# A change to a kernel

A Trainium2 kernel in raw Bass. Each change is traced through the code before it is run; then its result is given, and at the end why.

## The inputs

The reference program's inputs, by name, type and shape:

~~~text
L0_attn_x: float32 [8, 1024, 128]
L0_attn_ln_w: float32 [128]
L0_attn_ln_b: float32 [128]
L0_attn_in_proj_w: float32 [128, 800]
L0_attn_conv_w: float32 [512, 4]
L0_attn_conv_b: float32 [512]
L0_attn_dt_bias: float32 [32]
L0_attn_A_log: float32 [32]
L0_attn_D_skip: float32 [32]
L0_attn_rms_w: float32 [256]
L0_attn_out_proj_w: float32 [256, 128]
L0_attn_mlp_w1: float32 [128, 512]
L0_attn_mlp_b1: float32 [512]
L0_attn_mlp_w2: float32 [512, 128]
L0_attn_mlp_b2: float32 [128]
L0_ffn_Wr: float32 [128, 8]
L0_ffn_br: float32 [8]
L0_ffn_W1: float32 [8, 128, 512]
L0_ffn_b1: float32 [8, 512]
L0_ffn_W2: float32 [8, 512, 128]
L0_ffn_b2: float32 [8, 128]
~~~

## The kernel

This version passes the check below. Parts that the changes do not touch are left out, as marked.

~~~python
from contextlib import ExitStack
import concourse.bass as bass
from concourse import mybir
F32 = mybir.dt.float32
BF16 = mybir.dt.bfloat16
I32 = mybir.dt.int32
U32 = mybir.dt.uint32
ALU = mybir.AluOpType
ACT = mybir.ActivationFunctionType
AX = mybir.AxisListType
P = 128
SEQS, LEN, D = 8, 1024, 128
STEPS = LEN // P
TILES = SEQS * STEPS
TOKENS = SEQS * LEN
# ... lines 16 to 20 left out
CHUNK = 64
# ... lines 22 to 30 left out
COLS = SLOTS // P
FILLS = 2 * TOKENS // (8 * P)
ROWLEN = D + 2
STEEP = 2.0 ** 100
FAR = 65536.0
def need(eng, sem, t, back=0):
    value = t + 1 - back
    if not isinstance(value, int) or value > 0:
        eng.wait_ge(sem, value)
carrier = [None]
def need_apart(eng, sem, t, back=0):
    need(eng, sem, t, back)
# ... lines 43 to 60 left out
def build(nc, x, ln_w, ln_b, in_proj_w, conv_w, conv_b, dt_bias, A_log, D_skip, rms_w, out_proj_w,
          mlp_w1, mlp_b1, mlp_w2, mlp_b2, Wr, br, W1, b1, W2, b2, out):
    table = nc.dram_tensor("token_rows", (TOKENS, ROWLEN), F32, kind="Internal").ap()
    choice = nc.dram_tensor("choice_rows", (2 * TOKENS, D), F32, kind="Internal").ap()
    decays = nc.dram_tensor("decay_rows", (2, P, TILES * HEADS), F32, kind="Internal").ap()
    with ExitStack() as ctx:
        ctx.enter_context(nc.allow_non_contiguous_dma(reason="columns of a few hundred biases, one element a partition"))
        def sb(name, shape, dt=F32):
            return ctx.enter_context(nc.sbuf_tensor(name, shape, dt))
        stage_sems = []
        carrier[0] = nc.alloc_semaphore(name="carrier")
        def sem(name):
            s = nc.alloc_semaphore(name=name)
            stage_sems.append(s)
            return s
# ... lines 76 to 83 left out
        eps = sb("eps", [P, 1])
# ... lines 85 to 107 left out
        is_other, is_first = (sb(n, [P, COLS]) for n in ("is_other", "is_first"))
# ... lines 109 to 111 left out
        x1 = arena[:, 0:TILES * D].rearrange("p (t d) -> p t d", d=D)
        arena2 = sb("arena2", [P, TILES * ROWLEN])
# ... lines 114 to 116 left out
        arena3 = sb("arena3", [P, TILES * D])
# ... lines 118 to 125 left out
        with ExitStack() as st:
            st.callback(stage_over)
            def sbt(name, shape, dt=F32):
                return st.enter_context(nc.sbuf_tensor(name, shape, dt))
            def pst(name, shape):
                return st.enter_context(nc.psum_tensor(name, shape, F32))
            ONACT = 2
            QUARTERS = STEPS // 2
            QT = TILES // QUARTERS
# ... lines 135 to 137 left out
            xall = sbt("n_x", [P, TILES, D])
            hn = sbt("n_hn", [P, 2, SEQS, D])
            hc = sbt("n_hc", [P, SEQS - ONACT, D])
            stats = sbt("n_stats", [P, TILES, 6])
            sd2, scale2, sd1, shift2 = (sbt("n_" + n, [P, TILES]) for n in ("sd2", "scale2", "sd1", "shift2"))
# ... lines 143 to 154 left out
            s_x = [sem(f"n_x{g}") for g in range(STEPS)]
            (loaded, s_first, s_zrow, s_mask, s_ident, s_ones, s_masks, s_eps, s_stat, s_agg, s_root, s_sc, s_sh, s_hna, s_hc, s_hnp,
             s_turn, s_aff, s_halo, s_raw, s_raws, s_back, s_rawr, s_min, s_exp, s_ln, s_a, s_neg, s_dt, s_da, s_pc, s_post, s_pre,
             s_pg, s_gap, s_fin, s_all, s_fold) = (
                 sem("n_" + n) for n in (
                     "loaded", "first", "zrow", "mask", "ident", "ones", "masks", "eps", "stat", "agg", "root", "sc", "sh", "hna", "hc",
# ... lines 161 to 163 left out
            block = st.enter_context(nc.Block())
            def group(g):
                return slice(SEQS * g, SEQS * (g + 1))
# ... lines 167 to 171 left out
            def _(sp):
                for g in range(STEPS):
                    sp.dma_start(xall[:, group(g), :], x_v[g]).then_inc(s_x[g], 16)
# ... lines 175 to 187 left out
                assert len(loads) == LOADS
                for dst, src in loads:
                    sp.dma_start(dst, src).then_inc(loaded, 16)
                zeros = choice.rearrange("(n p r) d -> n p (r d)", p=P, r=8)
                sp.wait_ge(s_zrow, 1)
                for n in range(2 * TOKENS // (8 * P)):
                    sp.dma_start(zeros[n], zrow[:, :]).then_inc(filled, 16)
                sp.wait_ge(loaded, 16 * LOADS)
                need(sp, s_dt, QUARTERS - 1)
                sp.dma_start(decays[0], flat_all(dt)).then_inc(spilled, 16)
                need(sp, s_da, QUARTERS - 1)
                sp.dma_start(decays[1], flat_all(da)).then_inc(spilled, 16)
            @block.gpsimd
            def _(g_):
                g_.memset(ones[:, :], 1.0).then_inc(s_ones, 1)
                g_.memset(eps[:, :], EPS).then_inc(s_eps, 1)
# ... lines 204 to 209 left out
                g_.memset(xT[:, 0:SEQS, 0:HALO], 0.0).then_inc(s_halo, 1)
                n = 6
                g_.wait_ge(s_mask, n)
                def keep(ap, base, step, chan, cmp=ALU.is_ge, fill=0.0):
                    nonlocal n
                    g_.affine_select(out=ap, in_=ap, compare_op=cmp, fill=fill, base=base,
                                     pattern=[[step, ap.shape[-1]]], channel_multiplier=chan).then_inc(s_mask, 1)
# ... lines 217 to 220 left out
                for q in range(4):
                    part = centre[:, 32 * q:32 * q + 32]
                    if q % 2:
                        keep(part, 32 * q, 1, -1)
                        keep(part, -32 * q, 0, 1)
                    else:
                        keep(part, -32 * q - 1, -1, 1)
                        keep(part, 32 * q + 31, 0, -1)
                g_.sem_inc(s_masks, 1)
                def apply(g):
                    t = slice(SEQS * g + ONACT, SEQS * (g + 1))
                    wide = [P, SEQS - ONACT, D]
# ... lines 233 to 238 left out
                    g_.tensor_tensor(hn[:, g % 2, ONACT:SEQS, :], hc[:, :, :], scale2[:, t].unsqueeze(2).broadcast_to(wide),
# ... lines 240 to 243 left out
                for g in range(STEPS):
# ... lines 245 to 247 left out
                for c in range(P // CHUNK):
                    part = causal[:, CHUNK * c:CHUNK * (c + 1)]
                    keep(part, CHUNK * c, 1, -1)
                    keep(part, -CHUNK * c, 0, 1)
                halo(STEPS - 3)
                halo(STEPS - 2)
            @block.tensor
            def _(pe):
# ... lines 256 to 258 left out
                def turn(g):
# ... lines 260 to 262 left out
                    for b in range(SEQS):
# ... lines 264 to 279 left out
                def sums(q):
                    need(pe, s_da, q)
                    if q >= 2:
                        need(pe, s_aff, STEPS - 1)
                    pe.matmul(pC[q], centre[:, :], flat(da, q), start=True, stop=True).then_inc(s_pc, 1)
                def gaps(h):
                    c0, c1, c2 = 2 * QC * h, 2 * QC * h + QC, 2 * QC * h + 2 * QC
                    da_all = flat_all(da)
                    def rows_of(r, a0, a1, bank, at, first):
                        r = slice(32 * r, 32 * (r + 1))
# ... lines 290 to 309 left out
                for g in range(STEPS):
# ... lines 311 to 327 left out
            def _(a):
# ... lines 329 to 333 left out
                assert len(first) == FIRST
# ... lines 335 to 337 left out
                a.activation(warm[:, :], eps[:, :], ACT.Sqrt, bias=eps2[:, 0:1])
                def root(g):
                    need(a, s_agg, g)
                    a.activation(sd2[:, group(g)], mv[:, group(g), 1], ACT.Sqrt, bias=eps2[:, 0:1], scale=1.0 + EPS).then_inc(s_root, 1)
                def apply(g):
                    need(a, s_sh, g)
                    need(a, s_turn, g, 2)
                    for b in range(ONACT):
                        t = SEQS * g + b
                        i = a.activation(hn[:, g % 2, b, :], xall[:, t, :], ACT.Identity, bias=shift2[:, t:t + 1], scale=scale2[:, t:t + 1])
                    i.then_inc(s_hna, 1)
                def affine(g):
                    need(a, s_turn, g)
                    for h in range(2):
                        t = SEQS * g + 4 * h
                        i = a.activation(xT[:, t:t + 4, HALO:XBLK], pT[g % 2][:, h, :].rearrange("p (t c) -> p t c", c=P),
                                         ACT.Identity, bias=lnb[:, 0:1], scale=lnw[:, 0:1])
# ... lines 355 to 362 left out
                def ln(q):
                    need(a, s_exp, q)
                    a.activation(flat(work, q), flat(work, q), ACT.Ln, bias=1.0).then_inc(s_ln, 1)
                def powers(q):
                    need(a, s_pc, q)
                    a.activation(flat(pre, q), pC[q], ACT.Exp, scale=-1.0).then_inc(s_pre, 1)
                    a.activation(flat(post, q), pC[q], ACT.Exp).then_inc(s_post, 1)
                for g in range(STEPS):
# ... lines 371 to 379 left out
                apply(STEPS - 1)
                affine(STEPS - 2)
                kept(QUARTERS - 2)
                a.activation(sd1[:, :], mv[:, :, 1], ACT.Sqrt, bias=eps[:, 0:1]).then_inc(s_root, 1)
# ... lines 384 to 386 left out
                affine(STEPS - 1)
# ... lines 388 to 399 left out
            def _(v):
                def statistics(g):
                    v.wait_ge(s_x[g], 16)
                    for b in range(SEQS):
                        i = v.bn_stats(stats[:, SEQS * g + b, :], xall[:, SEQS * g + b, :])
                    i.then_inc(s_stat, 1)
                def moments(g):
                    need(v, s_stat, g)
                    for b in range(SEQS):
                        i = v.bn_aggr(mv[:, SEQS * g + b, :], stats[:, SEQS * g + b, :])
                    i.then_inc(s_agg, 1)
                def invert(g):
                    need(v, s_root, g)
                    v.reciprocal(scale2[:, group(g)], sd2[:, group(g)]).then_inc(s_sc, 1)
                def shift(g):
                    need(v, s_sc, g)
                    need(v, s_agg, g)
                    v.scalar_tensor_tensor(out=shift2[:, group(g)], in0=mv[:, group(g), 0], scalar=-1.0, in1=scale2[:, group(g)],
                                           op0=ALU.mult, op1=ALU.mult).then_inc(s_sh, 1)
# ... lines 419 to 436 left out
                for g in range(STEPS):
# ... lines 438 to 441 left out
                    if g >= 1:
                        shift(g - 1)
# ... lines 444 to 448 left out
                invert(STEPS - 1)
                shift(STEPS - 1)
# ... lines 451 to 453 left out
                need(v, s_root, STEPS)
                v.reciprocal(rstd[:, :], sd1[:, :]).then_inc(s_all, 1)
# ... lines 456 to 469 left out
        with ExitStack() as st:
            st.callback(stage_over)
            G2 = 2
            PAIRS = TILES // G2
            W = G2 * P
            WI = G2 * INNER
            BACK = SEQS // G2
            def sbt(name, shape, dt=F32):
                return st.enter_context(nc.sbuf_tensor(name, shape, dt))
            def pst(name, shape=[P, 512]):
                return st.enter_context(nc.psum_tensor(name, shape, F32))
# ... lines 481 to 488 left out
            state = sbt("s_state", [P, SEQS, INNER])
# ... lines 490 to 505 left out
            (s_z0, s_ptx, s_ptb, s_xt, s_bt, s_bs, s_cs, s_pg, s_gm, s_xa, s_dx, s_ps, s_sa, s_ua, s_sb, s_st, s_py, s_y1,
             s_y2, s_pz, s_zs, s_yg, s_sq, s_pyt, s_yt, s_po, s_o) = (sem("s_" + n) for n in (
                 "zero", "ptx", "ptb", "xt", "bt", "bs", "cs", "pg", "gm", "xa", "dx", "ps", "sa", "ua", "sb", "st", "py", "y1",
                 "y2", "pz", "zs", "yg", "sq", "pyt", "yt", "po", "o"))
            s_u, s_tap0, s_tap1, s_tap2, s_tap3 = ([sem(f"s_{n}{m}") for m in range(4)] for n in ("u", "ta", "tb", "tc", "td"))
            s_tap = [s_tap0, s_tap1, s_tap2, s_tap3]
            s_far, s_ext, s_inv, s_all, s_row = (sem("s_" + n) for n in ("far", "ext", "inv", "all", "row"))
            s_xf, s_mr, s_mm = (sem("s_" + n) for n in ("xfirst", "mr", "mm"))
            block = st.enter_context(nc.Block())
# ... lines 515 to 531 left out
            def _(sp):
                sp.dma_start(x_first[:, :, :], x.rearrange("b (s p) d -> s p b d", p=P)[0]).then_inc(s_xf, 16)
            @block.gpsimd
            def _(g):
                def carry_a(p):
                    need(g, s_py, p, 3)
                    need(g, s_ua, p, 3)
                    need(g, s_st, p, BACK)
                    g.tensor_tensor(heads(sa[:, p % 3, :]), heads(mine(p)), spread(gapA, p), ALU.mult).then_inc(s_sa, 1)
                def scale(p):
# ... lines 542 to 563 left out
                staged([(1, carry_a), (1, scale), (3, gated), (1, skip)])
            @block.tensor
            def _(pe):
# ... lines 567 to 589 left out
                def gram(p):
# ... lines 591 to 593 left out
                    for t in range(G2):
                        r = slice(P * t, P * (t + 1))
# ... lines 596 to 602 left out
                def states(p):
                    need(pe, s_bt, p)
                    need(pe, s_xa, p)
                    need(pe, s_st, p, 1)
                    for t in range(G2):
                        for c in range(2):
                            r = slice(CHUNK * c, CHUNK * (c + 1))
# ... lines 610 to 612 left out
                def outputs(p):
                    need(pe, s_gm, p)
                    need(pe, s_y1, p, 1)
                    for t in range(G2):
                        n = slice(INNER * t, INNER * (t + 1))
# ... lines 618 to 621 left out
                    for t in range(G2):
                        n = slice(INNER * t, INNER * (t + 1))
                        for c, carried in enumerate((sa[:, p % 3, n], sB[:, p % 2, n])):
                            r = slice(CHUNK * c, CHUNK * (c + 1))
# ... lines 626 to 647 left out
            def _(a):
                def first_tap(m):
                    def stage(p):
# ... lines 651 to 658 left out
                        a.activation(by_tile(cv[:, p % 2, m, :]), columns(m)[:, :, 0:P], ACT.Identity,
                                     bias=tap_b[:, m:m + 1], scale=tap_w[:, m, 0:1]).then_inc(s_tap[0][m], 1)
# ... lines 661 to 696 left out
                def residual_first(p):
# ... lines 698 to 703 left out
                    for i in range(2):
                        t = 2 * q + i
                        a.activation(res[:, q, i, :], x_first[:, t, :], ACT.Identity, bias=minus_m[:, t:t + 1], scale=rstd[:, t:t + 1])
# ... lines 707 to 709 left out
            def _(v):
# ... lines 711 to 732 left out
                def add_b(p):
                    need(v, s_sb, p)
                    v.tensor_tensor(mine(p), sB[:, p % 2, :], pS[1][:, 0:WI], ALU.add).then_inc(s_st, 1)
# ... lines 736 to 739 left out
                def extremes_of(p):
                    if 4 <= p < 12:
                        k = p - 4
                        part = post[:, TILES // 4 * (k // 2):TILES // 4 * (k // 2 + 1), :].rearrange("p t h -> p (t h)")
                        v.tensor_reduce(extremes[:, 4 * (k % 2) + k // 2:4 * (k % 2) + k // 2 + 1], part, AX.X,
# ... lines 745 to 749 left out
                    if p == 15:
                        v.wait_ge(s_ext, 2)
                        v.reciprocal(inverse[:, :], extreme[:, 1:2]).then_inc(s_inv, 1)
# ... lines 753 to 764 left out
        with nc.If(is_steep > 0):
            with ExitStack() as st:
                st.callback(stage_over)
                def sbt(name, shape, dt=F32):
                    return st.enter_context(nc.sbuf_tensor(name, shape, dt))
                def pst(name, shape=[P, 512]):
                    return st.enter_context(nc.psum_tensor(name, shape, F32))
# ... lines 772 to 780 left out
                state = sbt("g_state", [P, SEQS, INNER])
# ... lines 782 to 784 left out
                (s_masks, s_const, s_done, s_u, s_tap, s_xs, s_b, s_c, s_z, s_pz, s_ptr, s_xt, s_bt, s_da, s_sums, s_exp, s_pg,
                 s_g, s_xd, s_xr, s_dx, s_ud, s_pd, s_ed, s_w, s_py, s_pi, s_ps, s_dec, s_ya, s_yb, s_yc, s_yg, s_pyt, s_yt,
                 s_po) = (sem("g_" + n) for n in (
                     "masks", "const", "done", "u", "tap", "xs", "b", "c", "z", "pz", "ptr", "xt", "bt", "da", "sums", "exp", "pg",
                     "g", "xd", "xr", "dx", "ud", "pd", "ed", "w", "py", "pi", "ps", "dec", "ya", "yb", "yc", "yg", "pyt", "yt",
                     "po"))
                s_dts = sem("g_dts")
                block = st.enter_context(nc.Block())
# ... lines 793 to 801 left out
                def _(sp):
                    sp.wait_ge(spilled, 32)
                    sp.dma_start(dts.rearrange("p t h -> p (t h)"), decays[0]).then_inc(s_dts, 16)
                    sp.dma_start(das.rearrange("p t h -> p (t h)"), decays[1]).then_inc(s_dts, 16)
                @block.gpsimd
                def _(g):
# ... lines 808 to 810 left out
                    g.affine_select(out=upto[:, :], in_=upto[:, :], compare_op=ALU.is_ge, fill=0.0, base=0,
                                    pattern=[[1, P]], channel_multiplier=-1).then_inc(s_masks, 1)
                    g.affine_select(out=after[:, :], in_=after[:, :], compare_op=ALU.is_ge, fill=0.0, base=-1,
                                    pattern=[[-1, P]], channel_multiplier=1).then_inc(s_masks, 1)
                @block.tensor
                def _(pe):
                    pe.wait_ge(s_masks, 4)
                    with pe.Fori(0, TILES) as t:
# ... lines 819 to 848 left out
                        pe.matmul(pS[:, 0:INNER], cs[:, :], at_tile(state, t & (SEQS - 1)), start=True, stop=True).then_inc(s_pi, 1)
# ... lines 850 to 861 left out
                def _(a):
                    with a.Fori(0, TILES) as t:
                        need(a, s_u, t)
                        for m in range(4):
                            i = a.activation(cv[:, m, :], pU[m // 2][:, XBLK * (m % 2):XBLK * (m % 2) + P], ACT.Identity,
                                             bias=tap_b[:, m:m + 1], scale=tap_w[:, m, 0:1])
# ... lines 868 to 889 left out
                def _(v):
# ... lines 891 to 895 left out
                    with v.Fori(0, TILES) as t:
# ... lines 897 to 928 left out
                        mine = at_tile(state, t & (SEQS - 1))
# ... lines 930 to 933 left out
        with ExitStack() as st:
            st.callback(stage_over)
            NB, G = 4, 2
            GROUPS, N = TILES // G, G * P
            def sbt(name, shape, dt=F32):
                return st.enter_context(nc.sbuf_tensor(name, shape, dt))
            def pst(name, shape=[P, 512]):
                return st.enter_context(nc.psum_tensor(name, shape, F32))
            root_y, sd_y = (sbt("m_" + n, [P, TILES]) for n in ("rooty", "sdy"))
# ... lines 943 to 946 left out
            sd = sbt("m_sd", [P, 3, NB, G])
            rs = sbt("m_rs", [P, 3, NB, G])
# ... lines 949 to 958 left out
            s_x = [sem(f"m_x{k}") for k in range(2)]
            (s_r, s_res, s_h0, s_h0b, s_pT, s_hT, s_ph, s_h1a, s_h1b, s_pm, s_at, s_un, s_x1, s_xl, s_keep, s_px, s_xlT, s_pl,
             s_lg, s_hn) = (sem("m_" + n) for n in (
                 "r", "res", "h0", "h0b", "pT", "hT", "ph", "h1a", "h1b", "pm", "at", "un", "xone", "xl", "keep", "px",
                 "xlT", "pl", "lg", "hn"))
            s_ph2 = sem("m_ph2")
            s_extra2 = sem("m_extra2")
            s_st = [sem(f"m_st{i}") for i in range(3)]
            s_var = [sem(f"m_var{i}") for i in range(3)]
            s_sd = [sem(f"m_sd{i}") for i in range(3)]
            s_rs = [sem(f"m_rs{i}") for i in range(3)]
            x_v = x.rearrange("b (s p) d -> s p b d", p=P)
            block = st.enter_context(nc.Block())
            def skewed8(eng, stages):
                skewed(eng, GROUPS, 8, 16, stages)
            @block.sync
            def _(sp):
                for k in range(2):
                    sp.dma_start(rows[:, bass.ds(SEQS * k, SEQS), 0:D], x_v[k]).then_inc(s_x[k], 16)
                with sp.Fori(1, STEPS // 2) as j:
                    for k in range(2):
                        sp.wait_ge(s_x[k], 16 * j)
                        sp.dma_start(rows[:, bass.ds(2 * SEQS * j + SEQS * k, SEQS), 0:D],
# ... lines 982 to 985 left out
            def _(g_):
# ... lines 987 to 990 left out
                def add_x(g, m):
                    need_apart(g_, s_un, g)
                    g_.tensor_tensor(tiles(x1, g), rows[:, bass.ds(G * g, G), 0:D], un[:, m % NB], ALU.add).then_inc(s_x1, 1)
# ... lines 994 to 998 left out
            def _(a):
                def root(n):
                    def stage(g, m):
                        k = m % NB
                        need(a, s_var[n], g)
                        need(a, s_rs[n], g, NB)
                        a.activation(sd[:, n, k], mv[:, n, k, :, 1], ACT.Sqrt, bias=eps[:, 0:1]).then_inc(s_sd[n], 1)
                    return stage
                def centre_x(g, m):
# ... lines 1008 to 1011 left out
                    for i in range(G):
                        t = bass.ds(G * g + i, 1)
                        ins = a.activation(res[:, m % NB, i, :], rows[:, t, 0:D].rearrange("p a d -> p (a d)"), ACT.Identity, bias=minus_m[:, t], scale=rstd[:, t])
                    ins.then_inc(s_res, 1)
                def turned(g, m):
                    need(a, s_pT, g)
                    need(a, s_ph, g, NB)
                    a.activation(hT[:, m % NB, :], pT[:, 0:N], ACT.Identity, bias=lnb[:, 0:1], scale=lnw[:, 0:1]).then_inc(s_hT, 1)
                def relus(g, m):
                    need(a, s_pm, g, NB)
                    for half_, (ready, done) in enumerate(((s_ph, s_h1a), (s_ph2, s_h1b))):
                        need(a, ready, g)
                        for c in range(2 * half_, 2 * half_ + 2):
                            ins = a.activation(h1[:, m % NB, c, :], pH[half_][:, N * (c % 2):N * (c % 2 + 1)], ACT.Relu,
                                               bias=b1_col[:, c:c + 1])
# ... lines 1027 to 1031 left out
                a.activation(sd_y[:, :], ssq[:, :], ACT.Sqrt, bias=eps[:, 0:1], scale=1.0 / INNER).then_inc(s_extra2, 1)
                skewed8(a, [(0, centre_x), (1, root(0)), (7, root(1)), (10, root(2)), (3, turned), (12, turned_xl), (4, relus)])
            @block.vector
            def _(v):
                def x1_of(g):
                    return lambda i: x1[:, bass.ds(G * g + i, 1), :].rearrange("p a d -> p (a d)")
                def statistics(n, of):
                    def stage(g, m):
                        need(v, s_rs[n], g, NB)
                        need(v, (s_h0, s_at, s_x1)[n], g)
                        for i in range(G):
                            ins = v.bn_stats(stats[:, n, m % NB, i, :], of(g, m % NB)(i))
                        ins.then_inc(s_st[n], 1)
                    return stage
                def moments(n):
                    def stage(g, m):
                        need_apart(v, s_st[n], g)
                        for i in range(G):
                            ins = v.bn_aggr(mv[:, n, m % NB, i, :], stats[:, n, m % NB, i, :])
                        ins.then_inc(s_var[n], 1)
                    return stage
                def normed(n, dst, src, k, done):
                    for i in range(G):
                        ins = v.tensor_scalar(dst[:, k, i, :], src(i), mv[:, n, k, i, 0:1], rs[:, n, k, i:i + 1],
# ... lines 1056 to 1073 left out
                def apply0(g, m):
                    need(v, s_rs[0], g)
# ... lines 1076 to 1082 left out
                def apply1(g, m):
                    need(v, s_rs[1], g)
                    need(v, s_x1, g, NB)
                    normed(1, un, of_at(g, m % NB), m % NB, s_un)
                def apply2(g, m):
                    need(v, s_rs[2], g)
# ... lines 1089 to 1095 left out
                def invert(n):
                    def stage(g, m):
                        need(v, s_sd[n], g)
                        v.reciprocal(rs[:, n, m % NB], sd[:, n, m % NB]).then_inc(s_rs[n], 1)
                    return stage
                v.wait_ge(s_extra2, 1)
                v.reciprocal(root_y[:, :], sd_y[:, :]).then_inc(s_r, 1)
# ... lines 1103 to 1146 left out
        with ExitStack() as st:
            st.callback(stage_over)
            def sbt(name, shape, dt=F32):
                return st.enter_context(nc.sbuf_tensor(name, shape, dt))
            def pst(name, shape=[P, 512]):
                return st.enter_context(nc.psum_tensor(name, shape, F32))
            E = EXPERTS
            pr, eq, w, gt_, f1, f2, gates, selq = (sbt("r_" + n, [P, TILES, E]) for n in (
                "pr", "eq", "w", "gt", "f1", "f2", "gates", "selq"))
            rev = sbt("r_rev", [P, E])
            mx, sm, m1, m2, wm = (sbt("r_" + n, [P, TILES]) for n in ("mx", "sm", "m1", "m2", "wm"))
            slot, part_i = (sbt("r_" + n, [P, TILES], I32) for n in ("slot", "part"))
            col_of, lane_of, high = (sbt("r_" + n, [P, 2 * TILES, 2], BF16) for n in ("col", "lane", "high"))
# ... lines 1160 to 1162 left out
            SETS = 2 * TILES // SET
# ... lines 1164 to 1166 left out
            acc, vals, vacant = sbt("r_acc", [P, 2, COLS]), sbt("r_vals", [P, COLS]), sbt("r_vacant", [P, COLS])
            pL = pst("r_pL")
            s_hot, s_mm, s_rows = sem("r_hot"), sem("r_mm"), sem("r_rows")
            s_here, s_high, s_low, s_bits = (sem("r_" + n) for n in ("here", "high", "low", "bits"))
# ... lines 1171 to 1181 left out
            base = sbt("r_base", [P, 1])
# ... lines 1183 to 1185 left out
            s_c, s_v, s_ex, s_exp, s_q, s_pg, s_tot, s_end, s_off, s_pos, s_pi, s_go = (
                sem("r_" + n) for n in ("c", "v", "ex", "exp", "q", "pg", "tot", "end", "off", "pos", "pi", "go"))
            s_digit, s_cand, s_later, s_found, s_cnt_v, s_cnt_a, s_hi, s_low_i, s_lo, s_fine = (
                sem("r_" + n) for n in ("digit", "cand", "later", "found", "cnt_v", "cnt_a", "hi", "low_i", "lo", "fine"))
            LOW = 7
            COARSE, FINE = 10, 4
            ROUNDS = COARSE + FINE
            unit = [1.0] * COARSE + [2.0 ** -LOW] * FINE
            step = [5.0 ** (COARSE - 1 - i) for i in range(COARSE)] + [5.0 ** (FINE - 1 - i) * 2.0 ** -LOW for i in range(FINE)]
            start_of = [(step[i], 2 * step[i], unit[i] / 2 - 3 * step[i], unit[i] / 2 - 4 * step[i]) for i in range(ROUNDS)]
            starts = sbt("r_starts", [P, ROUNDS, 4])
            moves = sbt("r_moves", [P, ROUNDS, 4])
            block = st.enter_context(nc.Block())
# ... lines 1199 to 1212 left out
            def over_e(ap):
                return ap.unsqueeze(2).broadcast_to([P, TILES, E])
            def by_chunk(ap, q):
                return ap.rearrange("p (h q b) e -> p q e b h", h=2, q=4)[:, q]
            @block.gpsimd
            def _(g):
                g.memset(full[:, :], 1.0).then_inc(s_c, 1)
# ... lines 1220 to 1226 stand in the diff
                g.iota(own[:, :], [[0, 1]], base=0, channel_multiplier=1, allow_small_or_imprecise_dtypes=True).then_inc(s_c, 1)
                g.memset(base[:, :], -1.0).then_inc(s_c, 1)
                g.wait_ge(s_c, 5)
                n = 5
                se = same_e[:, :].rearrange("p (e c) -> p e c", c=16)
                for b_, s_, m_ in ((0, -16, 1), (15, 16, -1)):
                    g.affine_select(out=se, in_=se, compare_op=ALU.is_ge, fill=0.0, base=b_, pattern=[[s_, E], [0, 16]],
                                    channel_multiplier=m_).then_inc(s_c, 1)
                    n += 1
                    g.wait_ge(s_c, n)
                g.affine_select(out=before[:, :], in_=same_e[:, :], compare_op=ALU.is_ge, fill=0.0, base=-1,
                                pattern=[[1, P]], channel_multiplier=-1).then_inc(s_c, 1)
                for e in range(1, E):
                    g.affine_select(out=base[:, :], in_=base[:, :], compare_op=ALU.is_ge, fill=REGION * e - 1.0,
                                    base=16 * e - 1, pattern=[[0, 1]], channel_multiplier=-1).then_inc(s_c, 1)
                    g.wait_ge(s_c, n + 1 + e)
                g.memset(enough[:, 0:2], float(CAP))
                g.memset(enough[:, 2:4], float(2 * CAP - TOKENS))
                for i in range(ROUNDS):
                    for o in range(4):
                        g.memset(starts[:, i, o:o + 1], start_of[i][o])
                    g.memset(moves[:, i, 0:2], step[i])
                    ins = g.memset(moves[:, i, 2:4], -step[i])
# ... lines 1250 to 1256 stand in the diff
                sp.wait_ge(s_rows, 16 * STEPS)
            @block.scalar
            def _(a):
                a.wait_ge(s_ex, 1)
                a.activation(pr[:, :, :], gt_[:, :, :], ACT.Exp).then_inc(s_exp, 1)
                a.wait_ge(s_low_i, 1)
                a.activation(lo[:, :], lo_i[:, :], ACT.Copy, scale=2.0 ** -LOW).then_inc(s_lo, 1)
                def counted_above(i):
# ... lines 1265 to 1267 left out
                    for o in range(2):
                        ins = a.activation(signs[:, o, :], src[:, :], ACT.Sign, bias=cand[:, 2 + o:3 + o], accum_out=cnt[:, 2 + o:3 + o])
# ... lines 1270 to 1272 left out
                def low_digit(j, k):
# ... lines 1274 to 1276 left out
                    a.activation(digits[:, k, :, 1, :], here[:, k], ACT.Identity, scale=own[:, 0:1]).then_inc(s_low, 1)
# ... lines 1278 to 1307 left out
            def _(v):
                chain = [0]
                def link(ins):
                    chain[0] += 1
                    ins.then_inc(s_v, 1)
                    v.wait_ge(s_v, chain[0])
                def first_of(first, weight):
                    link(v.tensor_tensor(w[:, :, :], eq[:, :, :], rev[:, :].unsqueeze(1).broadcast_to([P, TILES, E]), ALU.mult))
                    link(v.tensor_reduce(weight, w[:, :, :], AX.X, ALU.max))
                    link(v.tensor_tensor(first, w[:, :, :], over_e(weight), ALU.is_equal))
                link(v.tensor_reduce(mx[:, :], logits[:, :, :], AX.X, ALU.max))
                v.tensor_tensor(gt_[:, :, :], logits[:, :, :], over_e(mx[:, :]), ALU.subtract).then_inc(s_ex, 1)
                link(v.tensor_tensor(eq[:, :, :], logits[:, :, :], over_e(mx[:, :]), ALU.is_equal))
# ... lines 1321 to 1324 left out
                link(v.reciprocal(m1[:, :], sm[:, :]))
# ... lines 1326 to 1328 left out
                link(v.tensor_tensor(eq[:, :, :], gt_[:, :, :], over_e(m2[:, :]), ALU.is_equal))
# ... lines 1330 to 1347 left out
                def counts(i):
                    need(v, s_cand, i)
                    src = hi if i < COARSE else fine
                    for o in range(2):
                        ins = v.tensor_scalar((above, same)[o][:, :], src[:, :], cand[:, o:o + 1], 0.0, ALU.is_ge, ALU.add,
# ... lines 1353 to 1360 left out
                def decide(i):
                    need(v, s_tot, i)
                    v.scalar_tensor_tensor(out=reach[:, :], in0=pC[:, 0:4], scalar=1.0, in1=enough[:, :], op0=ALU.mult, op1=ALU.is_ge,
# ... lines 1364 to 1395 left out
                link(v.tensor_scalar(same[:, :], fine[:, :], t, None, ALU.is_equal))
# ... lines 1397 to 1404 left out
                v.tensor_scalar(offs[:, 5:6], offs[:, 4:5], -1.0, float(CAP), ALU.mult, ALU.add).then_inc(s_v, 1)
                chain[0] += 1
                link(v.tensor_tensor(offs[:, 6:7], offs[:, 0:1], offs[:, 1:2], ALU.add))
                link(v.tensor_scalar(offs[:, 6:7], offs[:, 6:7], base[:, 0:1], -FAR, ALU.add, ALU.add))
# ... lines 1409 to 1418 left out
                for c, f in enumerate((f1, f2)):
                    link(v.tensor_tensor(w[:, :, :], f[:, :, :], gates[:, :, :], ALU.mult))
                    link(v.tensor_reduce(mx[:, :], w[:, :, :], AX.X, ALU.add))
                    link(v.tensor_scalar(slot[:, :], mx[:, :], FAR, None, ALU.add))
                    link(v.tensor_scalar(part_i[:, :], slot[:, :], P - 1, None, ALU.bitwise_and))
                    link(v.tensor_copy(lane_of[:, TILES * c:TILES * (c + 1), :], part_i[:, :].unsqueeze(2).broadcast_to([P, TILES, 2])))
                    link(v.tensor_scalar(part_i[:, :], slot[:, :], 7, None, ALU.logical_shift_right))
                    link(v.tensor_copy(col_of[:, TILES * c:TILES * (c + 1), :], part_i[:, :].unsqueeze(2).broadcast_to([P, TILES, 2])))
                def mark(j, k):
                    i = 4 * j + k
                    need(v, s_low, i, 4)
                    v.tensor_tensor(paired(here[:, k]), counted(cols, COLS), twice(col_of, i, COLS), ALU.is_equal).then_inc(s_here, 1)
                    need(v, s_mm, i, 4)
                    v.tensor_tensor(paired(hot[:, k]), counted(lanes, P), twice(lane_of, i, P), ALU.is_equal).then_inc(s_hot, 1)
                    need(v, s_here, i)
                    v.tensor_tensor(paired(digits[:, k, :, 0, :]), paired(here[:, k]), twice(high, i, COLS), ALU.mult).then_inc(s_high, 1)
# ... lines 1435 to 1449 stand in the diff
        with ExitStack() as st:
            st.callback(stage_over)
            sizes = []
            for e in range(EXPERTS):
                sizes += (2, 4, 4) if e == 0 else (4, 4, 2) if e == EXPERTS - 1 else (4, 3, 3)
            TOTAL = len(sizes)
            STEP = TOTAL // EXPERTS
            starts = [sum(sizes[:n]) for n in range(TOTAL + 1)]
            assert starts[TOTAL] == COLS
# ... lines 1459 to 1462 left out
            def sbt(name, shape, dt=F32):
                return st.enter_context(nc.sbuf_tensor(name, shape, dt))
            def pst(name, shape=[P, 512]):
                return st.enter_context(nc.psum_tensor(name, shape, F32))
            xg = arena2[:, 0:RING * WIDE * ROWLEN].rearrange("p (k i c) -> p k i c", k=RING, c=ROWLEN)
            yo = arena3[:, 0:RING * WIDE * D].rearrange("p (k i d) -> p k i d", k=RING, d=D)
            g1, g2, gate = (sbt("e_" + n, [P, RING, WIDE]) for n in ("g1", "g2", "gate"))
            xgT = sbt("e_xgT", [P, 3, WIDE * P])
            hb = sbt("e_h", [P, 2, NF, WIDE * P])
            oT = sbt("e_oT", [P, 2, WIDE * P])
            we1 = sbt("e_w1", [P, 2, FF])
            we2 = sbt("e_w2", [P, 2, NF, D])
# ... lines 1475 to 1496 stand in the diff
                        if 0 <= i - lag < steps:
                            stage(i - lag)
            pT = [pst("e_pT0"), pst("e_pT1")]
            pH = [pst(f"e_pH{c}") for c in range(NF)]
            pO, pB = pst("e_pO"), pst("e_pB")
            s_we = [sem("e_we0"), sem("e_we1")]
            s_xg = [sem(f"e_xg{k}") for k in range(RING)]
            s_scat = [sem(f"e_scat{k}") for k in range(RING)]
            (s_rows, s_turned, s_bias, s_g1, s_g2, s_gate, s_pt, s_xgT, s_ph, s_h, s_po, s_o, s_pb, s_yo) = (
                sem("e_" + n) for n in ("rows", "turned", "bias", "g1", "g2", "gate", "pt", "xgT", "ph", "h", "po", "o", "pb", "yo"))
            block = st.enter_context(nc.Block())
            def staged(stages):
                in_turn(TOTAL, stages)
            def expert(n):
                return n // STEP
            def columns(n):
                return slice(starts[n], starts[n + 1])
            def blocks_upto(n):
                return sum(sizes[m] for m in range(n % RING, n + 1, RING))
# ... lines 1516 to 1520 left out
            def _(sp):
                sp.dma_start(brows[0:EXPERTS * NF, :], b1.rearrange("e (c p) -> (e c) p", p=P)).then_inc(s_rows, 16)
                sp.dma_start(brows[EXPERTS * NF:NR, :], b2).then_inc(s_rows, 16)
                for e in range(EXPERTS):
                    if e >= 2:
                        need(sp, s_po, STEP * (e - 1) - 1)
                    sp.dma_start(we1[:, e % 2, :], W1[e]).then_inc(s_we[e % 2], 16)
                    sp.dma_start(we2[:, e % 2], W2[e].rearrange("(c p) d -> p c d", p=P)).then_inc(s_we[e % 2], 16)
# ... lines 1529 to 1539 stand in the diff
            def _(g):
                def fetch(n):
                    need(g, s_pt, n, RING)
                    need(g, s_g1, n, RING)
                    need(g, s_g2, n, RING)
                    for i in range(sizes[n]):
                        c = starts[n] + i
                        g.indirect_dma_start(xg[:, n % RING, i, :], None, table,
                                             bass.IndirectOffsetOnAxis(ap=token_of[:, c:c + 1], axis=0),
                                             bounds_check=TOKENS - 1, oob_is_err=False).then_inc(s_xg[n % RING], 16)
                def leave(n):
                    need(g, s_yo, n)
                    for i in range(sizes[n]):
                        c = starts[n] + i
                        g.indirect_dma_start(choice, bass.IndirectOffsetOnAxis(ap=choice_of[:, c:c + 1], axis=0),
                                             yo[:, n % RING, i, :], None, bounds_check=2 * TOKENS - 1,
                                             oob_is_err=False).then_inc(s_scat[n % RING], 16)
                g.wait_ge(filled, 16 * FILLS)
# ... lines 1558 to 1565 stand in the diff
                    arrived(pe, n)
                    need(pe, s_xgT, n, 2)
                    for i in range(sizes[n]):
                        ins = pe.transpose(pT[n % 2][:, P * i:P * (i + 1)], xg[:, n % RING, i, 0:D], ident[:, :])
                    ins.then_inc(s_pt, 1)
                def up(n):
                    weights(pe, n)
# ... lines 1573 to 1597 left out
            def _(a):
                def silus(n):
                    need(a, s_po, n, 2)
                    w = P * sizes[n]
                    for c in range(NF):
                        f = NF * expert(n) + c
                        need(a, s_ph, NF * n + c)
                        a.activation(hb[:, n % 2, c, 0:w], pH[c][:, 0:w], ACT.Silu, bias=bcols[:, f:f + 1]).then_inc(s_h, 1)
                def outs(n):
                    need(a, s_po, n)
                    need(a, s_pb, n, 2)
                    w = P * sizes[n]
                    f = EXPERTS * NF + expert(n)
                    a.activation(oT[:, n % 2, 0:w], pO[:, 0:w], ACT.Identity, bias=bcols[:, f:f + 1]).then_inc(s_o, 1)
                a.wait_ge(s_turned, 1)
                a.activation(bcols[:, :], pB[:, 0:NR], ACT.Copy).then_inc(s_bias, 1)
                a.wait_ge(s_bias, 1)
# ... lines 1615 to 1625 stand in the diff
            def _(v):
                def gates_of(n):
                    k, w = n % RING, sizes[n]
                    arrived(v, n)
                    need(v, s_yo, n, RING)
                    v.tensor_tensor(g1[:, k, 0:w], xg[:, k, 0:w, D], is_first[:, columns(n)], ALU.mult).then_inc(s_g1, 1)
                    v.tensor_tensor(g2[:, k, 0:w], xg[:, k, 0:w, D + 1], is_other[:, columns(n)], ALU.mult).then_inc(s_g2, 1)
# ... lines 1633 to 1641 left out
                    need(v, s_pb, n)
                    if n >= RING:
                        v.wait_ge(s_scat[k], 16 * blocks_upto(n - RING))
                    need(v, s_gate, n)
                    v.tensor_tensor(yo[:, k, 0:w, :], pB[:, 0:P * w].rearrange("p (i d) -> p i d", d=D),
                                    gate[:, k, 0:w].unsqueeze(2).broadcast_to([P, w, D]), ALU.mult).then_inc(s_yo, 1)
                staged([(4, results), (0, fetched), (0, gates_of)])
# ... lines 1649 to 1671 stand in the diff
        'L0_attn_mlp_b1', 'L0_attn_mlp_w2', 'L0_attn_mlp_b2', 'L0_ffn_Wr', 'L0_ffn_br', 'L0_ffn_W1', 'L0_ffn_b1',
        'L0_ffn_W2', 'L0_ffn_b2']
def kernel(**inputs):
    import numpy as _np
    import concourse.bacc as _bacc
    from concourse import mybir as _mybir
    from concourse.bass_utils import run_bass_kernel_spmd as _run
# ... lines 1679 to 1684 left out
    args.append(nc.dram_tensor("out_0_dram", (SEQS, LEN, D), F32, kind="ExternalOutput").ap())
# ... lines 1686 to 1688 left out
~~~

## The check

Each version is built for the chip and then run in the instruction-level simulator with its race detector on. The run must end, and the outputs must be finite and agree with the reference within bounds. A version can fail by a data race, a semaphore race, a deadlock, NaN or inf, wrong values, a read of memory that it has not written, or a refusal by the build. The simulator fills memory that was never written with NaN and refuses most reads of bytes that still belong to an earlier tile.

## Change 1, to the kernel above

~~~diff
--- before.py
+++ after.py
@@ -1220,7 +1220,7 @@
                 g.memset(same_e[:, :], 1.0).then_inc(s_c, 1)
                 g.iota(rev[:, :], [[-1, E]], base=E, channel_multiplier=0, allow_small_or_imprecise_dtypes=True).then_inc(s_c, 1)
                 for c in range(2):
-                    g.iota(high[:, TILES * c:TILES * (c + 1), :], [[1, STEPS], [STEPS, SEQS], [0, 2]], base=1 + TILES * c, channel_multiplier=0,
+                    g.iota(high[:, TILES * c:TILES * (c + 1), :], [[1, TILES], [0, 2]], base=1 + TILES * c, channel_multiplier=0,
                            allow_small_or_imprecise_dtypes=True)
                 g.iota(cols[:, :], [[1, COLS]], base=0, channel_multiplier=0, allow_small_or_imprecise_dtypes=True)
                 g.iota(lanes[:, :], [[1, P]], base=0, channel_multiplier=0, allow_small_or_imprecise_dtypes=True)
@@ -1250,7 +1250,7 @@
                 ins.then_inc(s_bits, 1)
             @block.sync
             def _(sp):
-                rows_d = table.rearrange("(b s p) c -> s p b c", s=STEPS, p=P)
+                rows_d = table.rearrange("(p s b) c -> s p b c", s=STEPS, p=P)
                 sp.wait_ge(s_go, 2)
                 for step in range(STEPS):
                     sp.dma_start(rows_d[step], rows[:, SEQS * step:SEQS * (step + 1), :]).then_inc(s_rows, 16)
@@ -1435,15 +1435,17 @@
                 sets(v, mark)
                 v.wait_ge(s_mm, SETS)
                 link(v.tensor_copy(acc[:, :, :].rearrange("p d c -> p (d c)"), pL[:, 0:2 * COLS]))
-                link(v.scalar_tensor_tensor(out=vals[:, :], in0=acc[:, 0, :], scalar=float(P), in1=acc[:, 1, :],
+                link(v.scalar_tensor_tensor(out=vals[:, :], in0=acc[:, 1, :], scalar=float(TILES), in1=acc[:, 0, :],
                                             op0=ALU.mult, op1=ALU.add))
-                link(v.tensor_scalar(vals[:, :], vals[:, :], -float(P), None, ALU.add))
-                link(v.tensor_scalar(vacant[:, :], acc[:, 0, :], 0.0, FAR + P, ALU.is_equal, ALU.mult))
-                link(v.tensor_scalar(is_other[:, :], vals[:, :], float(TOKENS), None, ALU.is_ge))
+                link(v.tensor_scalar(vals[:, :], vals[:, :], -1.0, None, ALU.add))
+                link(v.tensor_scalar(vacant[:, :], acc[:, 0, :], 0.0, FAR, ALU.is_equal, ALU.mult))
+                link(v.tensor_scalar(is_other[:, :], acc[:, 0, :], float(TILES + 1), None, ALU.is_ge))
                 link(v.tensor_scalar(is_first[:, :], is_other[:, :], -1.0, 1.0, ALU.mult, ALU.add))
-                link(v.tensor_tensor(acc[:, 1, :], vals[:, :], vacant[:, :], ALU.add))
+                link(v.tensor_tensor(vacant[:, :], vals[:, :], vacant[:, :], ALU.add))
+                link(v.scalar_tensor_tensor(out=acc[:, 1, :], in0=is_other[:, :], scalar=float(TOKENS - TILES), in1=vacant[:, :],
+                                            op0=ALU.mult, op1=ALU.add))
                 link(v.tensor_copy(choice_of[:, :], acc[:, 1, :]))
-                link(v.scalar_tensor_tensor(out=vals[:, :], in0=is_other[:, :], scalar=-float(TOKENS), in1=vals[:, :],
+                link(v.scalar_tensor_tensor(out=vals[:, :], in0=is_other[:, :], scalar=-float(TILES), in1=vals[:, :],
                                             op0=ALU.mult, op1=ALU.add))
                 link(v.tensor_scalar(vals[:, :], vals[:, :], 0.0, None, ALU.max))
                 link(v.tensor_copy(token_of[:, :], vals[:, :]))
@@ -1475,22 +1477,29 @@
             brows = sbt("e_brows", [NR, P])
             bcols = sbt("e_bcols", [P, NR])
             CG = 4
-            GROUPS = TILES // CG
-            ys = arena3[:, :].rearrange("p (g v d) -> p g v d", v=CG, d=D)
-            yb = arena2[:, 0:TILES * D].rearrange("p (g v d) -> p g v d", v=CG, d=D)
+            widths = [CG] * 14 + [2, 2, 2, 1, 1]
+            GROUPS = len(widths)
+            first_tile = [sum(widths[:g]) for g in range(GROUPS + 1)]
+            assert first_tile[GROUPS] == TILES
+            ys = arena3[:, :].rearrange("p (t d) -> p t d", d=D)
+            yb = arena2[:, 0:TILES * D].rearrange("p (t d) -> p t d", d=D)
             c_st = sbt("c_stats", [P, 2, CG, 6])
             c_mv = sbt("c_mv", [P, GROUPS, CG, 2])
             c_rs = sbt("c_rs", [P, GROUPS, CG])
             c_sd = sbt("c_sd", [P, GROUPS, CG])
             c_sh = sbt("c_shift", [P, GROUPS, CG])
+            c_nm = sbt("c_minus", [P, GROUPS, CG])
             s_in = [sem(f"c_in{g}") for g in range(GROUPS)]
-            (s_ys2, s_st, s_var, s_sd, s_rs, s_sh, s_yna, s_ot, s_out) = (
-                sem("c_" + n) for n in ("ys", "st", "var", "sd", "rs", "shift", "yna", "ot", "out"))
-            first_v = choice[0:TOKENS].rearrange("(u v s p) d -> s u p v d", v=CG, s=STEPS, p=P)
-            other_v = choice[TOKENS:2 * TOKENS].rearrange("(u v s p) d -> s u p v d", v=CG, s=STEPS, p=P)
-            out_v = out.rearrange("(u v) (s p) d -> s u p v d", v=CG, p=P)
+            (s_ys2, s_st, s_var, s_nm, s_sd, s_rs, s_sh, s_yna, s_ot, s_out) = (
+                sem("c_" + n) for n in ("ys", "st", "var", "minus", "sd", "rs", "shift", "yna", "ot", "out"))
+            first_v = choice[0:TOKENS].rearrange("(p s b) d -> s p b d", s=STEPS, p=P)
+            other_v = choice[TOKENS:2 * TOKENS].rearrange("(p s b) d -> s p b d", s=STEPS, p=P)
+            out_v = out.rearrange("b (s p) d -> s p b d", p=P)
+            def of_group(g):
+                return slice(first_tile[g], first_tile[g + 1])
             def part(v_, g):
-                return v_[g // 2, g % 2]
+                step, b = divmod(first_tile[g], SEQS)
+                return v_[step][:, b:b + widths[g], :]
             def in_turn(steps, stages):
                 for i in range(steps + max(lag for lag, _ in stages)):
                     for lag, stage in stages:
@@ -1529,11 +1538,11 @@
                 for n in range(TOTAL - RING, TOTAL):
                     sp.wait_ge(s_scat[n % RING], 16 * blocks_upto(n))
                 def load(g):
-                    sp.dma_start(ys[:, g], part(first_v, g)).then_inc(s_in[g], 16)
-                    sp.dma_start(yb[:, g], part(other_v, g)).then_inc(s_in[g], 16)
+                    sp.dma_start(ys[:, of_group(g)], part(first_v, g)).then_inc(s_in[g], 16)
+                    sp.dma_start(yb[:, of_group(g)], part(other_v, g)).then_inc(s_in[g], 16)
                 def store(g):
                     need(sp, s_ot, g)
-                    sp.dma_start(part(out_v, g), ys[:, g]).then_inc(s_out, 16)
+                    sp.dma_start(part(out_v, g), ys[:, of_group(g)]).then_inc(s_out, 16)
                 in_turn(GROUPS, [(0, load), (8, store)])
                 sp.wait_ge(s_out, 16 * GROUPS)
             @block.gpsimd
@@ -1558,8 +1567,15 @@
                 staged([(0, fetch), (LAG, leave)])
                 def both(n):
                     g.wait_ge(s_in[n], 32)
-                    g.tensor_tensor(ys[:, n], ys[:, n], yb[:, n], ALU.add).then_inc(s_ys2, 1)
-                in_turn(GROUPS, [(0, both)])
+                    g.tensor_tensor(ys[:, of_group(n)], ys[:, of_group(n)], yb[:, of_group(n)], ALU.add).then_inc(s_ys2, 1)
+                def minus_mean(n):
+                    need(g, s_var, n)
+                    g.tensor_scalar(c_nm[:, n, 0:widths[n]], c_mv[:, n, 0:widths[n], 0], -1.0, None, ALU.mult).then_inc(s_nm, 1)
+                def shift(n):
+                    need(g, s_nm, n)
+                    need(g, s_rs, n)
+                    g.tensor_tensor(c_sh[:, n, 0:widths[n]], c_nm[:, n, 0:widths[n]], c_rs[:, n, 0:widths[n]], ALU.mult).then_inc(s_sh, 1)
+                in_turn(GROUPS, [(1, shift), (0, both), (0, minus_mean)])
             @block.tensor
             def _(pe):
                 def turn(n):
@@ -1615,11 +1631,13 @@
                 staged([(2, silus), (3, outs)])
                 def rooted(g):
                     need(a, s_var, g)
-                    a.activation(c_sd[:, g, :], c_mv[:, g, :, 1], ACT.Sqrt, bias=eps[:, 0:1]).then_inc(s_sd, 1)
+                    w = widths[g]
+                    a.activation(c_sd[:, g, 0:w], c_mv[:, g, 0:w, 1], ACT.Sqrt, bias=eps[:, 0:1]).then_inc(s_sd, 1)
                 def normal(g):
                     need(a, s_sh, g)
-                    for i in range(CG):
-                        ins = a.activation(ys[:, g, i, :], ys[:, g, i, :], ACT.Identity, bias=c_sh[:, g, i:i + 1], scale=c_rs[:, g, i:i + 1])
+                    for i in range(widths[g]):
+                        t = first_tile[g] + i
+                        ins = a.activation(ys[:, t, :], ys[:, t, :], ACT.Identity, bias=c_sh[:, g, i:i + 1], scale=c_rs[:, g, i:i + 1])
                     ins.then_inc(s_yna, 1)
                 in_turn(GROUPS, [(0, rooted), (1, normal)])
             @block.vector
@@ -1649,23 +1667,20 @@
                 def moments(g):
                     need(v, s_var, g, 2)
                     need(v, s_ys2, g)
-                    for i in range(CG):
-                        ins = v.bn_stats(c_st[:, g % 2, i, :], ys[:, g, i, :])
+                    for i in range(widths[g]):
+                        ins = v.bn_stats(c_st[:, g % 2, i, :], ys[:, first_tile[g] + i, :])
                     ins.then_inc(s_st, 1)
                 def combined(g):
                     need(v, s_st, g)
-                    for i in range(CG):
+                    for i in range(widths[g]):
                         ins = v.bn_aggr(c_mv[:, g, i, :], c_st[:, g % 2, i, :])
                     ins.then_inc(s_var, 1)
                 def inverse(g):
                     need(v, s_sd, g)
-                    v.reciprocal(c_rs[:, g, :], c_sd[:, g, :]).then_inc(s_rs, 1)
-                    need(v, s_rs, g)
-                    v.scalar_tensor_tensor(out=c_sh[:, g, :], in0=c_mv[:, g, :, 0], scalar=-1.0, in1=c_rs[:, g, :],
-                                           op0=ALU.mult, op1=ALU.mult).then_inc(s_sh, 1)
+                    v.reciprocal(c_rs[:, g, 0:widths[g]], c_sd[:, g, 0:widths[g]]).then_inc(s_rs, 1)
                 def add_x1(g):
                     need(v, s_yna, g)
-                    v.tensor_tensor(ys[:, g], ys[:, g], x1[:, CG * g:CG * (g + 1), :], ALU.add).then_inc(s_ot, 1)
+                    v.tensor_tensor(ys[:, of_group(g)], ys[:, of_group(g)], x1[:, of_group(g), :], ALU.add).then_inc(s_ot, 1)
                 in_turn(GROUPS, [(0, moments), (1, inverse), (0, combined), (2, add_x1)])
 _INS = ['L0_attn_x', 'L0_attn_ln_w', 'L0_attn_ln_b', 'L0_attn_in_proj_w', 'L0_attn_conv_w', 'L0_attn_conv_b',
         'L0_attn_dt_bias', 'L0_attn_A_log', 'L0_attn_D_skip', 'L0_attn_rms_w', 'L0_attn_out_proj_w', 'L0_attn_mlp_w1',
~~~

### Trace

1. The hunks in order, as alterations only.
 - a) gpsimd, stage r: the `high` iota (bf16, [P,64,2] per choice) gets pattern `[[1, TILES], [0, 2]]`.
 - b) sync: `rows_d` views the DRAM `table` as `(p s b) c`.
 - c) vector: `vals`, `vacant`, `is_other`, `acc[:, 1, :]`, `choice_of` and `token_of` are recomputed on `link`/`s_v`.
 - d) stage e declarations: `widths`, `GROUPS`, `first_tile`; `ys`/`yb` by tile; new `c_nm` and `s_nm`; new `first_v`, `other_v`, `out_v`, `part`.
 - e) sync: `load` and `store` use `of_group`; `s_in`, `s_out`.
 - f) gpsimd: `both` changed, `minus_mean` and `shift` added; `s_ys2`, `s_nm`, `s_sh`.
 - g) scalar: `rooted` and `normal` by width.
 - h) vector: `moments`, `combined`, `inverse`, `add_x1` by width; the `c_sh` write leaves `inverse`.

2. Hunk a. Old value at tile t=8s+b was 1+64c+s+8b; new value is 1+64c+t. Output shape is 64x2, and the pattern counts are 64 and 2. The range is 1 to 128, and every integer there is exact in bf16. Each element is named once, so this one is settled.

3. Hunk b. TOKENS = 8192 = 128·8·8. Row p, tile 8·step+b goes to table row 64p+8·step+b = 64p+t. `rows[:, SEQS*step:SEQS*(step+1), :]` has shape [128,8,130], and `rows_d[step]` is the same. At p=127, t=63 the row is 8191, in bounds.

4. Hunk c. Do the ids agree with step 3? `digits[..., 0, :]` carries `high` and `digits[..., 1, :]` carries `own` = p, so acc0 = 1+64c+t and acc1 = p. `vals` = 64p+1+64c+t-1 = 64p+64c+t.
 - First choice, p=5, t=10: vals=330, `is_other`=0 (11 < 65), choice row 330, token 330.
 - Second choice of the same token: acc0=75, vals=394, `is_other`=1; choice row 394+8128 = 8522 = 8192+330; token 394-64 = 330.
 - Vacant: acc0=0, acc1=0, vals=-1, `vacant`=65536, choice 65535, beyond 2·TOKENS-1 and dropped by the bounds check; token max(-1,0)=0.
 - Every writer is inside `link`, which waits for its completion. `acc[:, 1, :]` is overwritten only after its read, and acc0 stays intact for both its readers. All values are below 2^24, exact for the fp32 datapath.

5. Hunk d. Widths are 14·4 = 56, then 2+2+2+1+1 = 8, total 64; GROUPS = 19. Does a group cross a step of 8 tiles? Group 13 starts at 52: step 6, b=4, width 4, ends at 8. Groups 14 to 18 start at 56, 58, 60, 62, 63: step 7, b=0,2,4,6,7, widths 2,2,2,1,1. None crosses. `first_v` row 64p+8s+b matches step 4, and `out_v` at (b, 128s+p) keeps the tile order that `x1` uses. Space grows by 96 B for `c_mv`, 3·48 B and 304 B for `c_nm` per partition: small. Four more semaphores in a stage of its own; `stage_over` is left out.

6. Hunk e. `load(0)` follows waits on the last RING scatter semaphores, hence every `choice` write. Each group has its own `s_in[g]`, reaching 32 from two DMAs. At i=8 the queue does `load(8)` then `store(0)`, which needs `s_ot` ≥ 1. At the end `s_out` must reach 304 = 16·19, and there are 19 stores.

7. Hunk f operands. `minus_mean` reads SBUF `c_mv[..., 0]` after `need(g, s_var, n)` and writes SBUF `c_nm`. `shift` reads `c_nm` after `s_nm` and `c_rs` after `s_rs`. No PSUM is touched, so GpSimd can access the operands of both. Each writer precedes its reader by a semaphore.

8. Hunk f order. Can `shift` wait on something that itself needs a later gpsimd instruction? The helper runs `for i in range(...)`, `for lag, stage in stages:`, then `if 0 <= i - lag < steps: stage(i - lag)`, in listed order. The gpsimd list is `[(1, shift), (0, both), (0, minus_mean)]`; the vector list is `[(0, moments), (1, inverse), (0, combined), (2, add_x1)]`.
 - i=0, gpsimd: `both(0)` waits `s_in[0]` ≥ 32, raises `s_ys2` to 1; `minus_mean(0)` waits `s_var` ≥ 1.
 - i=0, vector: `moments(0)` waits `s_ys2` ≥ 1 and raises `s_st`; `combined(0)` raises `s_var` to 1. gpsimd then raises `s_nm` to 1.
 - i=1, gpsimd: `shift(0)` comes first. `need(g, s_nm, 0)` passes. `need(g, s_rs, 0)` waits for `s_rs` ≥ 1, raised only by `v.reciprocal(c_rs...)` in `inverse(0)`.
 - i=1, vector: `moments(1)` comes first. `need(v, s_var, 1, 2)` has value 0 and is skipped. `need(v, s_ys2, 1)` waits for `s_ys2` ≥ 2, raised only by `both(1)`, which gpsimd issues after `shift(0)`.
 - `inverse(0)` stands behind `moments(1)` in the vector stream; `both(1)` stands behind `shift(0)` in the gpsimd stream.

9. Could another engine break the circle? Scalar does `rooted(0)` on `s_var` ≥ 1 and raises `s_sd` to 1, then `rooted(1)` waits `s_var` ≥ 2, which needs `combined(1)`. Sync can finish loads 0 to 8 and then waits for `s_ot` ≥ 1. Neither raises `s_rs` or `s_ys2`. The Trainium skill's overview says each engine has its own instruction stream and they synchronize only through semaphores, so a blocked wait is not passed by later work in that stream. The circle is closed: gpsimd holds `s_ys2` at 1, vector holds `s_rs` at 0.

10. Hunks g and h otherwise. Tile indices `first_tile[g] + i` with width 1 at g=18 give tile 63. `c_st` reuse at g-2 is covered by `s_var`. With `c_sh` now from gpsimd, `normal` needs both `s_sh` and `c_rs`; `s_sh` implies `s_rs`. No second fault shows.

11. Weighing. The renumbering of rows, the uneven groups and the operands hold. The circular wait at i=1 between `shift(0)` and `moments(1)` does not depend on timing: it should be met on every schedule, before the first output store. No earlier race or build refusal is visible. The forecast is a hang in the last stage.

Verdict before the run: it deadlocks (chance of passing: 3 in 100).

### Result

The version deadlocked.

~~~text
DeadlockException: Deadlock detected!
simulate(): machine quiescent with 29 timeline(s) still parked — deadlock:
  core 0 I-10588: parked on SemWait { wait: SyncWait { sync_type: semaphore, id: 130, ant_name: Some("c_ot"), wait_mode: sem_ge_imm, wait_value: Some(1), wait_reg: None }, receive_overhead_ns: 0 }
  core 0 I-11207: parked on SemWait { wait: SyncWait { sync_type: semaphore, id: 127, ant_name: Some("c_rs"), wait_mode: sem_ge_imm, wait_value: Some(1), wait_reg: None }, receive_overhead_ns: 35 }
  core 0 I-12263: parked on SemWait { wait: SyncWait { sync_type: semaphore, id: 124, ant_name: Some("c_var"), wait_mode: sem_ge_imm, wait_value: Some(2), wait_reg: None }, receive_overhead_ns: 8 }
[cut]
~~~

## Trying a fix

Step 8 found it: the timeline on `c_rs` ≥ 1 is `shift(0)`, `c_var` ≥ 2 is `rooted(1)`, `c_ot` ≥ 1 is `store(0)`. The cut message omits the `c_ys` wait. The repair must issue `both(1)` before `shift(0)`; one reordered gpsimd list supplies that.

~~~diff
--- before.py
+++ after.py
@@ -1576,5 +1576,5 @@
                     need(g, s_rs, n)
                     g.tensor_tensor(c_sh[:, n, 0:widths[n]], c_nm[:, n, 0:widths[n]], c_rs[:, n, 0:widths[n]], ALU.mult).then_inc(s_sh, 1)
-                in_turn(GROUPS, [(1, shift), (0, both), (0, minus_mean)])
+                in_turn(GROUPS, [(0, both), (1, shift), (0, minus_mean)])
             @block.tensor
             def _(pe):
~~~

At each turn `both(g)` now raises `s_ys2` before `shift(g - 1)` waits, so `moments(g)` passes and `inverse(g - 1)` raises `s_rs`. `minus_mean(g)` then follows `combined(g)`, and `store(0)` needs only groups 0 to 2. No storage or increment count changes. The remaining risk is a wrong value or race in the renumbering or uneven groups that the hang hid; the traced arithmetic makes that small. Chance of passing: 90 in 100.

The patched version passed the check.

The run confirms the patch for the race detector and these inputs; it was not run on a chip. It cures the fault and gives up no part of the change, only the placing of `shift(g)` ahead of `both(g + 1)`. "The repair must issue `both(1)` before `shift(0)`" is too narrow: putting `(1, inverse)` before `(0, moments)` on Vector would also open the circle. The renumbering and widths were not tested alone.

## Why change 1 failed

The deciding rule is in the code's stream order and in the Trainium skill's PSUM page: VectorE and GpSimdE queues are strict FIFO. In the original kernel, Pool's `in_turn` list held only `both`, and `c_sh` was computed on Vector right after its own reciprocal, so Pool had no wait on a Vector semaphore in this loop. The same circular wait would hang a chip (not run).

The trace in hindsight. Step 8 decided it, and step 9 rightly found that Scalar and Sync raise neither missing semaphore. One detail is false: step 4 speaks of both readers of acc0, but three instructions read it, those that write `vals`, `vacant` and `is_other`. Its conclusion stands, since nothing overwrites acc0 among them. Step 4 took the digit layout partly from matmul lines that are left out. The patched version keeps the row renumbering, the uneven widths and the new Pool operands, so the simulator accepts them together; the deadlocked run alone did not show that.

To carry over. When a stage moves to another engine inside a software-pipelined loop, run the trips of both engines' stage lists until every lagged stage has run once; here the circle closes on the second trip. Check that no lagged consumer stands before the current-trip producer that the other engine needs in order to reach its own lagged producer.
